# Transformer layer with sixteen-head attention and a routed feed-forward block

A Trainium2 kernel in raw Bass, and a series of changes to it. Each change is traced through the code, then its result is given.

The kernel treats 8 inputs of 16 heads as 64 head pairs with four query tiles each, 256 units in all. For a unit PE writes the scores of two heads to two PSUM banks, Vector takes the row maxima, Scalar the exponential, Pool the normalisation, and PE transposes the result for the product with the values. Units of pairs 1 to 62 go through `cycle(c)`, one program per engine, which also makes the query and key blocks of pair c + 1, a value block and, from c = 4, an output block; step loops run before and after. Operands are kept as high and low parts, and most products are three matmuls over `TERMS`. Counting semaphores such as `s_auxfull`, `s_exp`, `s_ptlo` and `s_pv` order the engines and hand each PSUM bank from its readers to its next writer.

## The inputs

The reference program's inputs, by name, type and shape:

~~~text
L0_attn_x: float32 [8, 512, 256]
L0_attn_gamma: float32 [256]
L0_attn_w_qkv: float32 [256, 3072]
L0_attn_w_out: float32 [1024, 256]
L0_ffn_router_w: float32 [256, 8]
L0_ffn_w1: float32 [256, 1024]
L0_ffn_b1: float32 [1024]
L0_ffn_w2: float32 [1024, 256]
L0_ffn_b2: float32 [256]
~~~

## The kernel

This version passes the check below. Parts that the changes do not touch are left out, as marked.

~~~python
from contextlib import ExitStack
import concourse.bass as bass
from concourse import mybir
F32 = mybir.dt.float32
F32R = mybir.dt.float32r
ALU = mybir.AluOpType
ACT = mybir.ActivationFunctionType
AX = mybir.AxisListType
P = 128
B, SEQ, D = 8, 512, 256
HEADS, DH = 16, 64
INNER = HEADS * DH
FF = 1024
EXPERTS = 8
TT = SEQ // P
KT = D // P
FT = FF // P
PAIRS = HEADS // 2
NPAIR = B * PAIRS
NHEAD = B * HEADS
NUNIT = 2 * NHEAD
SPB = 2 * HEADS
LN_EPS = 1e-5
RMS_EPS = 1e-12
LN_FLOOR = RMS_EPS ** 2 * LN_EPS / D
SCALE = DH ** -0.5
LN_SLOT = 13
LN_SLOTS = {5: 0, 7: 1, 9: 2, 11: 3, 13: 10, 15: 6, 17: 8, 19: 9, 21: 13}
LAST_LN_SLOT = NUNIT
SPLIT_STEP = 13
FIRST_STEP = -10
LAST_STEP = NUNIT // 2 + 1
STEPS = NUNIT // 2
SPB_STEPS = SPB // 2
FIRST_SLOT = LN_SLOT - SPB
LAST_SLOT = NUNIT + 3
FIRST_CYCLE, LAST_CYCLE = 1, NPAIR - 2
CYCLES = range(FIRST_CYCLE, LAST_CYCLE + 1)
TERMS = ((0, 0), (1, 0), (0, 1))
ROW_HALVES = (slice(0, DH), slice(DH, 2 * DH))
UP_SLOT = NUNIT
TAIL_UPS = 4
QUAD = 32
WARM = {FIRST_STEP: 12}
PS_SCORE = (0, 2)
PS_PT = (4, 6)
PS_XT = ((0, 1), (7, 3))
PS_FIRST = {("xt", 0): 0, ("xt", 1): 7, ("k", 0): 4, ("q", 0): 6, ("q", 1): 4, ("k", 1): 5, ("v", 0, 0): 4, ("v", 0, 1): 5}
PS_Q_FIRST = 5
PS_UP = (0, 1)
PS_ROUTER = 2
PS_DOWN = (5, 6, 4, 7)
PS_LAST_OUT = (3, 1)
def odd_banks(step):
    return PS_PT[0] if (step + 1) // 2 % 2 else PS_PT[1]
def even_banks(step):
    return PS_PT[0] + PS_PT[1] - odd_banks(step)
def in_turn(cycle, banks, turned):
    return banks if cycle % 2 else turned
def score_banks(n):
    pair, tile = divmod(n, TT)
    if pair not in CYCLES:
        return PS_SCORE[n % 2]
    return (in_turn(pair, 0, 2), in_turn(pair, 4, 6), in_turn(pair, 6, 4), in_turn(pair, 2, 0))[tile]
def tile_banks(n):
    pair, tile = divmod(n, TT)
    cycle = pair + tile // 2
    if cycle not in CYCLES:
        return odd_banks((n + 3) // 2) if n % 2 else even_banks((n + 2) // 2)
    return (in_turn(cycle, 0, 2), in_turn(cycle, 4, 6), in_turn(cycle, 6, 4), in_turn(cycle, 0, 2))[tile]
def value_bank(pair, h):
    if pair + 1 in CYCLES:
        return in_turn(pair + 1, 6, 4) + h
    step = 2 * pair + 3
    return even_banks(step) if h else odd_banks(step) + 1
def cycle_blocks(cycle):
    query_key = in_turn(cycle, 2, 0)
    blocks = [(query_key, "q", cycle + 1), (query_key + 1, "k", cycle + 1),
              (in_turn(cycle, 4, 6), "v", (cycle + 1) // 2, (cycle + 1) % 2)]
    if cycle >= 4:
        blocks.append((in_turn(cycle, 5, 7), "out", (cycle - 4) // 2, cycle % 2))
    return blocks
def plan_aux():
    plan, index, bank_of = {}, {}, []
    for step in range(FIRST_STEP, LAST_STEP + 1):
        if step // 2 in CYCLES:
            for bank, *task in cycle_blocks(step // 2) if step % 2 == 0 else ():
# ... lines 88 to 113 left out
def layer_kernel(nc, x, gamma_cols, w_qkv, w_out, router_w, w1, b1_cols, w2, b2_rows, ident, out):
# ... lines 115 to 119 left out
    blocks_dram = nc.dram_tensor("blocks_scratch", (2 * B - 1, P, TT, D), F32, kind="Internal").ap()
    x1_dram = nc.dram_tensor("x1_scratch", (B, P, TT, D), F32, kind="Internal").ap()
# ... lines 122 to 126 left out
    with ExitStack() as ctx:
        def sb(name, shape, dt, scope=ctx):
            return scope.enter_context(nc.sbuf_tensor(name, shape, dt))
        def sem(name):
            return ctx.enter_context(nc.semaphore(name))
        ps = ctx.enter_context(nc.psum_tensor("ps", [P, 8, 512], F32))
# ... lines 133 to 155 left out
        QL, QH, KH, KL = range(4)
        nat = sb("nat", [P, 2, 4, SEQ], F32R)
        NPROB = 3
        prob = sb("prob", [P, NPROB, 1024], F32)
        NHALF = 3
# ... lines 161 to 167 left out
        NATT = 3
# ... lines 169 to 270 left out
        N_SPREAD = 16 * (P // QUAD)
        def by_group(x):
            return x.rearrange("p k (g q) -> p k g q", g=P // QUAD)
        def aux_bank(block_no):
            return bank_of[block_no]
        def done_no(*task):
            return other_tasks.index(task) + 1
# ... lines 278 to 283 left out
        N_CONST = 2
        N_CHUNKS = 12
# ... lines 286 to 304 left out
        POOL_CHUNKS = (0, 1, 2, 3, 4, 5, 6, 7, 8, 9)
        POOL_HI = (1, 2, 3, 4, 5, 6, 7, 8, 9)
        slot_of_chunks = {-4: [0], 1: [1], 3: [2], 5: [3], 9: [4], 13: [5], 17: [6], 21: [7]}
        slot_of_chunks.update({NUNIT - 7: [8], NUNIT - 2: [9]})
        HIDDEN_SLOTS = [UP_SLOT + 2, UP_SLOT + 3]
# ... lines 310 to 316 left out
        def weight_stage(i):
            whole = (wstage[:, :], xn[:, :, :].rearrange("p t d -> p (t d)"),
                     xin[:, :, :].rearrange("p t d -> p (t d)"))[stage_of[i]]
            if i >= 6:
                return whole
            if i % 2 == 0:
                return whole.rearrange("p (k c n) -> p k c n", k=KT, c=2)
            return whole[:, 0:KT * 2 * P].rearrange("p (k n) -> p k n", k=KT)
        def wait_weight_loaded(eng, i):
            eng.wait_ge(s_wload[stage_of[i]], 16 * sum(loads_of[j] for j in range(i + 1) if stage_of[j] == stage_of[i]))
        def wait_weight_split(eng, i):
            if i in POOL_CHUNKS:
                eng.wait_ge(s_wlo_pool, POOL_CHUNKS.index(i) + 1)
            else:
                eng.wait_ge(s_wlo, i + 1 - sum(j < i for j in POOL_CHUNKS))
# ... lines 332 to 343 left out
        def ln_task(slot):
            if slot < FIRST_SLOT + SPB // 2:
                return (0, slot - FIRST_SLOT) if 0 <= slot - FIRST_SLOT < 9 else None
            b, rel = divmod(slot, SPB)
            return (b + 1, LN_SLOTS[rel]) if rel in LN_SLOTS and 0 <= b < B else None
        def split_step(step):
            b, rel = divmod(step, SPB_STEPS)
            return b + 1 if rel == SPLIT_STEP + (b == B - 1) and 0 <= b < B else None
# ... lines 352 to 354 left out
        def pair_at(step):
            pair, odd = divmod(step - 3, 2)
            return pair if not odd and 0 <= pair < NPAIR else None
# ... lines 358 to 367 left out
        def cycle_task(kind, cycle):
            task = next((task for _, *task in cycle_blocks(cycle) if task[0] == kind), None)
            return task and (aux_index[tuple(task)], 0, *task)
        def cycle_slots(cycle, half):
            return range(4 * cycle + 2 * half, 4 * cycle + 2 * half + 2)
        def cycle_input(cycle):
            return cycle // (SPB // TT) + 1 if cycle % (SPB // TT) == SPLIT_STEP // 2 and cycle < LAST_CYCLE else None
        def odd_tiles(n):
            t, u = divmod(n, 2)
            return [[p[:, t % NHALF, :, u * P + r * DH:u * P + (r + 1) * DH] for p in pT] for r in range(2)]
# ... lines 378 to 382 left out
        def bank_blocks(bank):
            return ps[:, bank, :].rearrange("p (a q) -> p a q", a=2 * TT)
# ... lines 385 to 499 left out
        def _(pe):
            def products(dst, stationary, moving, first, last):
                for n, (i, j) in enumerate(TERMS):
                    ins = pe.matmul(dst, stationary[i], moving[j], start=first and n == 0,
                                    stop=last and n == len(TERMS) - 1)
                return ins
            def scores(n):
# ... lines 507 to 514 left out
                if pair in CYCLES and n > TT:
# ... lines 516 to 521 left out
                    elif tile == 2:
                        pe.wait_ge(s_ptlo, 2 * (n - TT) + 2)
                    else:
                        pe.wait_ge(s_aux, done_no("k", pair + 1))
                elif n == NUNIT - TT:
                    pe.wait_ge(s_exp, 2 * (n - 1) + 2)
                elif n == NUNIT - TT + 1:
                    pe.wait_ge(s_ptlo, 2 * (n - 5) + 2)
                elif n >= 2:
                    pe.wait_ge(s_exp, 2 * (n - 2) + 2)
                q0 = tile * P
                part = nat[:, pair % 2]
# ... lines 534 to 546 left out
            def transpose_prob(n):
                bank = tile_banks(n)
                pair, tile = divmod(n, TT)
                if n == 0:
                    pass
                elif n == 1:
                    pe.wait_ge(s_aux, done_no("v", 0, 1))
                elif pair + tile // 2 in CYCLES:
                    if n == 2:
                        pe.wait_ge(s_ptlo, 2 * (n - 2) + 2)
                    elif tile == 2 or tile == 0:
                        pe.wait_ge(s_ptlo, 2 * (n - 1) + 2)
                    elif tile == 3:
                        pe.wait_ge(s_exp, 2 * (TT * (pair + 1)) + 2)
                    else:
                        pe.wait_ge(s_aux, done_no(*cycle_task("v", pair)[2:]))
                        if cycle_task("out", pair):
                            pe.wait_ge(s_added, added_no(*cycle_task("out", pair)[3:]))
                elif n == NUNIT - 6:
                    pe.wait_ge(s_ptlo, 2 * (n - 1) + 2)
                elif n == NUNIT - 5:
                    pe.wait_ge(s_ptlo, 2 * (n - 1) + 2)
                elif n == NUNIT - 4:
                    pe.wait_ge(s_halves, 2 * (NPAIR - 3) + 2)
                    pe.wait_ge(s_added, added_no(NPAIR // 2 - 3, 1))
                elif n == NUNIT - 1:
                    pe.wait_ge(s_ptlo, 2 * (n - 1) + 2)
                else:
                    pe.wait_ge(s_ptlo, 2 * (n - 2) + 2)
                    pe.wait_ge(s_halves, 2 * (NPAIR - 2) + (1 if n % 2 else 2))
                for a in range(2 * TT):
                    if a % TT == 0:
                        pe.wait_ge(s_prob, 2 * n + a // TT + 1)
                    for r in range(2):
                        rows = slice(r * DH, (r + 1) * DH)
                        ins = pe.transpose(ps[:, bank + r, a * DH:(a + 1) * DH],
                                           prob[rows, n % NPROB, a * P:(a + 1) * P], identity[rows, rows])
                        if a == 2 * TT - 1:
                            ins.then_inc(s_pt, 1)
            def weighted_values(pair):
                quad = pair // 2
                pe.wait_ge(s_aux, done_no("v", quad, 1))
                for h in range(2):
                    pe.wait_ge(s_ptlo, 2 * min(TT * pair + TT + h, NUNIT))
                    if pair == NPAIR - 1:
                        pe.wait_ge(s_added, added_no(NPAIR // 2 - 2, 1))
                    for part in range(2):
                        for k in range(TT):
                            ins = pe.matmul(ps[:, value_bank(pair, h), :], vbuf[:, quad % 2, k, pair % 2 * 2 + h, :],
                                            pT[part][:, halves_of(pair)[0], h * TT + k, :],
                                            start=part == 0 and k == 0, stop=part == 1 and k == TT - 1)
                    ins.then_inc(s_pv, 1)
            def values_begin(pair):
                pe.wait_ge(s_aux, done_no("v", pair // 2, 1))
                pe.wait_ge(s_ptlo, 2 * (TT * pair + TT - 1) + 2)
                pe.wait_ge(s_exp, 2 * (TT * (pair + 1) + 2) + 2)
                values_half(pair, 0, s_pv_first)
            def values_end(pair):
                pe.wait_ge(s_pv_first, 2 * pair + 2)
                values_half(pair, 1, s_pv)
            def values_half(pair, phase, done):
                for part in range(2):
                    for k in range(TT):
# ... lines 610 to 617 left out
                                ins.then_inc(done, 1)
            def query_key_begin(pair):
                if pair == FIRST_CYCLE + 1:
                    pe.wait_ge(s_exp, 2 * TT * FIRST_CYCLE)
                else:
                    pe.wait_ge(s_ptlo, 2 * (TT * (pair - 2)) + 2)
                if pair in (2, 4, 6):
                    wait_weight_split(pe, pair - 2)
                query_key_half(pair, 0, s_qk_first)
            def query_key_end(pair):
                pe.wait_ge(s_qk_first, 2 * (pair - FIRST_CYCLE - 1) + 2)
                query_key_half(pair, 1, s_auxfull)
            def query_key_half(pair, phase, done):
                banks = [aux_bank(aux_index[(kind, pair)]) for kind in "qk"]
                for k in range(KT):
                    if pair % PAIRS == 0 and phase == 0:
                        pe.wait_ge(s_xlo, KT * (pair // PAIRS - 1) + k + 1)
                    for term, (i, j) in enumerate(TERMS):
                        for r in range(2):
                            what = r ^ phase
                            base = what * INNER + pair % PAIRS * P
                            ins = pe.matmul(ps[:, banks[what], :], wqkv[i][ROW_HALVES[r], k, base:base + P],
                                            xT[j][ROW_HALVES[r], k, :],
                                            start=phase == 0 and k == 0 and term == 0,
                                            stop=phase == 1 and k == KT - 1 and term == len(TERMS) - 1)
                            if k == KT - 1 and term == len(TERMS) - 1:
                                ins.then_inc(done, 1)
            def first_product(dst, base, queries):
                halves_in = 1 if queries.stop <= SEQ // 2 else 2
                for i, j in ((0, 0), (0, 1), (1, 0)):
# ... lines 648 to 655 left out
                return ins
            def aux(step, block_no, place, kind, *args):
                tile = 2 * step - 3
                same_bank = [task for task in other_tasks
                             if aux_index[task] < block_no and aux_bank(aux_index[task]) == aux_bank(block_no)]
                if step // 2 in CYCLES:
                    pe.wait_ge(s_exp, 2 * (2 * step + 1) + (1 if kind == "v" else 2))
                elif step == STEPS - 2:
                    pe.wait_ge(s_halves, 2 * (NPAIR - 3) + 2)
                elif place in (1, 3) and 0 <= tile < NUNIT:
                    pe.wait_ge(s_ptlo, 2 * tile + (1 if place == 1 else 2))
                elif same_bank:
                    pe.wait_ge(s_aux, done_no(*same_bank[-1]))
# ... lines 669 to 677 left out
                elif kind in "qk":
# ... lines 679 to 682 left out
                    if pair == 0 and kind == "q":
                        first_product(ps[:, PS_Q_FIRST, 0:P], base, slice(0, P)).then_inc(s_q_first_full, 1)
                        ins = first_product(bank[:, P:], base, slice(P, SEQ))
                    elif pair == 0:
# ... lines 687 to 705 left out
                elif kind == "out":
# ... lines 707 to 710 left out
                    for i in range(2):
                        for pair in (2 * quarter, 2 * quarter + 1):
                            ins = products(bank[:, i * D:(i + 1) * D],
                                           [a[:, pair % NATT, pair_tokens(pair, 2 * part + i)] for a in attT],
                                           [w[:, pair % PAIRS, :] for w in wout], pair % 2 == 0, pair % 2 == 1)
                ins.then_inc(s_auxfull, 1)
            def last_outs():
                pe.wait_ge(s_gelu, FT)
                pe.wait_ge(s_att, NPAIR)
                for block_no, _, _, _, part in last_out:
                    for i in range(2):
                        for pair in (NPAIR - 2, NPAIR - 1):
                            ins = products(ps[:, aux_bank(block_no), i * D:(i + 1) * D],
                                           [a[:, pair % NATT, pair_tokens(pair, 2 * part + i)] for a in attT],
                                           [w[:, pair % PAIRS, :] for w in wout], pair % 2 == 0, pair % 2 == 1)
                    ins.then_inc(s_auxfull, 1)
            def wait_x2_split(c):
                if c == 0:
                    pe.wait_ge(s_xlo, KT * B)
                else:
                    pe.wait_ge(s_fxtlo, c)
            def route(c):
                wait_x2_split(c)
                if c >= 1:
                    pe.wait_ge(s_flt, c)
                else:
                    pe.wait_ge(s_exp, 2 * NUNIT)
                for k in range(KT):
                    for part in range(2):
# ... lines 740 to 743 left out
            def up(c, f):
                n = c * FT + f
                if n == 0:
                    wait_x2_split(0)
                    wait_weight_split(pe, 9)
                    pe.wait_ge(s_exp, 2 * NUNIT - 2)
                if n >= 2:
                    pe.wait_ge(s_gelu, n - 1)
# ... lines 752 to 782 left out
            SCORE_TILES = {1: (4,), STEPS - 1: (NUNIT - 1,)}
            def cycle(c):
# ... lines 785 to 789 left out
                transpose_prob(TT * c - 2)
                query_key_begin(c + 1)
                scores(TT * c + 1)
                query_key_end(c + 1)
                scores(TT * c + 2)
                transpose_prob(TT * c - 1)
                aux(2 * c, *cycle_task("v", c))
                if cycle_task("out", c):
                    aux(2 * c, *cycle_task("out", c))
                scores(TT * c + 3)
                transpose_prob(TT * c)
                values_begin(c - 1)
                transpose_prob(TT * c + 1)
                if c == LAST_CYCLE:
                    values_end(c - 1)
            pe.wait_ge(s_warm, 1)
# ... lines 806 to 840 left out
            for c in range(B):
# ... lines 842 to 845 left out
                if c == 0:
                    wait_weight_split(pe, N_CHUNKS - 1)
                    pe.wait_ge(s_added, added_no(NPAIR // 2 - 2, 1))
                    pe.wait_ge(s_halves, STEPS)
                down(c, 0)
                down(c, 1)
# ... lines 852 to 858 left out
        def _(act):
            def aux_hi(block_no, place, kind, *args):
                if kind == "out":
                    return
                if (kind, *args) == ("q", 0):
                    act.wait_ge(s_q_first_full, 1)
                elif kind == "q" and args[0] > FIRST_CYCLE:
                    act.wait_ge(s_auxfull, aux_index[("k", args[0])] + 1)
                else:
                    act.wait_ge(s_auxfull, block_no + 1)
                bank = ps[:, aux_bank(block_no), :]
                if kind == "xt":
                    tokens = slice(args[0] * SEQ // 2, (args[0] + 1) * SEQ // 2)
                    act.wait_ge(s_gain, 1)
                    for k in range(KT):
                        act.activation(xT[0][:, k, tokens], ps[:, PS_XT[args[0]][k], tokens], ACT.Copy, scale=gain[:, k:k + 1])\
                            .then_inc(s_xt_hi, 1)
                    return
                elif kind == "q":
                    pair, = args
                    if pair >= 2:
                        act.wait_ge(s_score, 2 * TT * (pair - 1))
                    start = P if pair == 0 else 0
                    if start:
                        act.activation(nat[:, 0, QH, 0:start], ps[:, PS_Q_FIRST, 0:start], ACT.Copy, scale=SCALE)\
                            .then_inc(s_q_first_hi, 1)
                        first_weights(2)
                        act.wait_ge(s_auxfull, block_no + 1)
                    ins = act.activation(nat[:, pair % 2, QH, start:], bank[:, start:], ACT.Copy, scale=SCALE)
                elif kind == "k":
                    pair, = args
                    ins = act.activation(nat[:, pair % 2, KH, :], bank, ACT.Copy)
                elif kind == "v":
                    quad, part = args
                    if part == 0 and quad >= 2:
                        act.wait_ge(s_pv, 4 * (quad - 1))
                    for t in range(2):
                        ins = act.activation(v_slots(quad, 2 * part + t)[:, :, 0::3, :],
                                             bank[:, t * D:(t + 1) * D].rearrange("p (g h d) -> p g h d", g=2, h=2),
                                             ACT.Copy)
                ins.then_inc(s_auxhi, 1)
            def x2_hi(c):
                act.wait_ge(s_spread, N_SPREAD * (B + c))
                act.activation(by_group(f_xT[0][c % 2]), xn_turned, ACT.Copy).then_inc(s_fxthi, 1)
            def transposed_hi(n):
                t = n // 2
                act.wait_ge(s_pt, 2 * n + 2)
                if n % 2 == 0:
                    if t >= NHALF:
                        act.wait_ge(s_pv, 2 * ((t - NHALF) // 2) + 2)
                    act.activation(even_tile(n)[0], two_bank_blocks(tile_banks(n)), ACT.Copy).then_inc(s_pthi, 2)
                    return
                for r in range(2):
                    act.activation(odd_tiles(n)[r][0], bank_blocks(tile_banks(n) + r), ACT.Copy).then_inc(s_pthi, 1)
            def exp(n, parts=(0, 1)):
                act.wait_ge(s_max, n + 1)
                if n >= NPROB:
                    act.wait_ge(s_pt, 2 * (n - NPROB) + 2)
                for j in parts:
                    act.activation(prob[:, n % NPROB, j * SEQ:(j + 1) * SEQ],
                                   ps[:, score_banks(n) + j, :], ACT.Exp,
                                   bias=negmax[:, n % 4, j:j + 1], accum_out=rowsum[:, n % 4, j:j + 1])\
                        .then_inc(s_exp, 1)
            def copy_halves(pair, h):
                act.wait_ge(s_pv, 2 * pair + (2 if pair + 1 in CYCLES else h + 1))
                if h == 0 and pair >= 1:
                    act.wait_ge(s_merge, 64 * pair)
                act.activation(halves_out[:, h, :], ps[:, value_bank(pair, h), :], ACT.Copy).then_inc(s_halves, 1)
            def gelu(n):
                act.wait_ge(s_up, n + 1)
                if n >= 3:
# ... lines 930 to 935 left out
            def split_weights(slot):
                for g in {FIRST_SLOT + 2: (0,), -7: (1,)}.get(slot, ()):
                    first_weights(g)
                for i in weight_slots(slot):
                    if i not in POOL_HI:
                        split_weight(i)
            def split_weight(i):
                wait_weight_loaded(act, i)
                act.activation(weight_chunk(i)[1][0], weight_stage(i), ACT.Copy).then_inc(s_whi, 1)
            def cycle(c):
                transposed_hi(TT * c - 3)
                if c > FIRST_CYCLE:
                    copy_halves(c - 2, 0)
                    copy_halves(c - 2, 1)
                transposed_hi(TT * c - 2)
                exp(TT * c)
                exp(TT * c + 1)
                aux_hi(*cycle_task("q", c))
                aux_hi(*cycle_task("k", c))
                transposed_hi(TT * c - 1)
                exp(TT * c + 2)
                aux_hi(*cycle_task("v", c))
                transposed_hi(TT * c)
                exp(TT * c + 3)
            for step in range(FIRST_STEP, LAST_STEP + 1):
                if step // 2 in CYCLES:
# ... lines 962 to 965 left out
                    if step == 1 and block_of_aux[2:] == ("v", 0, 0):
                        transposed_hi(0)
                        exp(2)
                    aux_hi(*block_of_aux)
                if step == 1:
                    exp(3)
                if step != STEPS - 2 and pair_at(step - 1) is not None:
                    copy_halves(pair_at(step - 1), 1)
                if 0 <= 2 * step - 3 < NUNIT:
                    transposed_hi(2 * step - 3)
                if step == STEPS - 2:
                    copy_halves(LAST_CYCLE - 1, 0)
                    copy_halves(LAST_CYCLE - 1, 1)
                if 0 <= 2 * step - 2 < NUNIT and step != 1:
                    transposed_hi(2 * step - 2)
                split_weights(2 * step)
                if step == LAST_STEP:
                    split_weight(10)
                if 0 <= 2 * step < NUNIT and step != 1:
# ... lines 985 to 1015 left out
        def _(pool):
            pool.memset(halves[:, :], -0.5).then_inc(s_half, 1)
            pool.wait_ge(s_half, 1)
            def powers(n, tiles=slice(0, TT)):
                pool.wait_ge(s_var, n + 1)
                pool.tensor_tensor(ln_scale[:, tiles], ln_var[:, tiles], halves[:, tiles], ALU.pow).then_inc(s_pow, 1)
            def first_lo(g):
                pool.wait_ge(s_first_hi, g + 1)
                pool.tensor_tensor(first_parts[g][1], first_stage[g], first_parts[g][0], ALU.subtract)\
                    .then_inc(s_first_lo_pool, 1)
            def times(dst, src, scalar):
                return pool.tensor_scalar(dst, src, scalar, 1.0, ALU.mult, ALU.mult)
            def hidden_hi(n):
                c, f = divmod(n, FT)
                pool.wait_ge(s_gelu, n + 1)
                if c == 0 and f in (0, TT):
                    pool.wait_ge(s_pv, 2 * NPAIR - 2 if f == 0 else 2 * NPAIR)
                if c >= 1 and f == 0:
                    pool.wait_ge(s_down, 2 * c)
                pool.tensor_scalar(hidden(0, f), f_h[n % 3], 1.0, 1.0, ALU.mult, ALU.mult)\
                    .then_inc(s_hhi, 1)
            def split_weight(i):
                hi_part, lo_part = weight_chunk(i)[1]
                if i in POOL_HI:
                    wait_weight_loaded(pool, i)
                    if i >= 8:
                        pool.wait_ge(s_auxfull, aux_index[("k", NPAIR - 1)] + 1)
                    times(hi_part, weight_stage(i), 1.0).then_inc(s_whi, 1)
                pool.wait_ge(s_whi, i + 1)
                pool.tensor_tensor(lo_part, weight_stage(i), hi_part, ALU.subtract).then_inc(s_wlo_pool, 1)
            def normalise_prob(n):
                pool.wait_ge(s_inv, n + 1)
                for j in range(2):
                    p = prob[:, n % NPROB, j * SEQ:(j + 1) * SEQ]
                    times(p, p, rowinv[:, n % 4, j:j + 1]).then_inc(s_prob, 1)
            def attention_out(pair):
                pool.wait_ge(s_merge, 64 * (pair + 1))
                pool.tensor_tensor(att_hi_v[:, :], att_hi_v[:, :], att_lo_v[:, :], ALU.add).then_inc(s_head, 1)
                pool.wait_ge(s_head, pair + 1)
                if pair >= NATT:
                    pool.wait_ge(s_auxfull, aux_index[("out", (pair - NATT) // 2, 1)] + 1)
                times(attT[0][:, pair % NATT, :], att_hi_v[:, :], 1.0).then_inc(s_atthi, 1)
                pool.wait_ge(s_atthi, pair + 1)
                pool.tensor_tensor(attT[1][:, pair % NATT, :], att_hi_v[:, :], attT[0][:, pair % NATT, :],
                                   ALU.subtract).then_inc(s_att, 1)
            def input_hi(m):
                pool.wait_ge(s_spread, N_SPREAD * m)
                pool.wait_ge(s_auxfull, aux_index[("v", 4 * m - 1, 1)] + 1)
                for k in range(KT):
                    times(by_group(xT[0])[:, k], xn_turned[:, k], gain[:, k:k + 1] if m < B else 1.0).then_inc(s_xhi, 1)
            def cycle(c):
                normalise_prob(TT * c - 1)
                for slot in range(TT * (c - 1), TT * c):
# ... lines 1069 to 1084 left out
            for step in range(FIRST_STEP, LAST_STEP + 1):
# ... lines 1086 to 1088 left out
                    continue
                if step == -4:
                    first_lo(1)
                    first_lo(2)
                if 0 <= 2 * step - 1 < NUNIT:
                    normalise_prob(2 * step - 1)
                task = ln_task(2 * step - 1)
                if 2 * step - 1 == LAST_LN_SLOT + 1:
                    powers(B + 2)
                elif task == (0, 4):
                    powers(0, slice(0, 2))
                    powers(1, slice(2, TT))
                    pool.wait_ge(s_const, 16 * N_CONST)
                    pool.tensor_scalar(gain[:, :], gamma_sb[:, :], 1.0, 1.0, ALU.add, ALU.mult).then_inc(s_gain, 1)
                    pool.wait_ge(s_xn_first, TT)
                    first_lo(0)
                elif task and task[0] and task[1] == 3:
                    powers(task[0] + 1)
                if 0 <= 2 * step < NUNIT:
                    normalise_prob(2 * step)
                if step == STEPS - 2:
                    attention_out(LAST_CYCLE - 1)
                if step == STEPS - 1:
                    input_hi(B)
                    split_weight(9)
                if pair_at(step - 1) is not None and step == STEPS:
                    attention_out(pair_at(step - 1))
                for slot in (2 * step, 2 * step + 1):
                    for i in weight_slots(slot):
                        if i in POOL_CHUNKS and i < 8:
                            split_weight(i)
                    if slot in HIDDEN_SLOTS:
                        hidden_hi(HIDDEN_SLOTS.index(slot))
            for c in range(B):
                for f in range(len(HIDDEN_SLOTS) if c == 0 else 0, FT):
                    hidden_hi(c * FT + f)
                if c == 0:
                    pool.wait_ge(s_hlo, FT)
                    attention_out(NPAIR - 1)
                if c + 2 < B:
                    powers(B + c + 3)
        @block.vector
        def _(dve):
# ... lines 1132 to 1137 left out
            def statistics_step(src, t, first, last, variance, op):
                ins = dve.bn_stats(ln_stats[:, t, :], src)
                if t == last:
# ... lines 1141 to 1144 left out
                    tiles = slice(first, last + 1)
                    dve.tensor_scalar(ln_var[:, tiles], ln_mv[:, tiles, 1], variance, None, op).then_inc(s_var, 1)
            def attention_statistics(src, t, first, last):
                statistics_step(src, t, first, last, LN_FLOOR, ALU.max)
# ... lines 1149 to 1153 left out
            def lo(dst, full, hi, scale=None):
                if scale is None:
                    return dve.tensor_tensor(dst, full, hi, ALU.subtract)
                return dve.scalar_tensor_tensor(dst, full, scale, hi, ALU.mult, ALU.subtract)
            def aux_done(block_no, place, kind, *args):
                bank = ps[:, aux_bank(block_no), :]
                if kind == "out":
                    quarter, part = args
                    dve.wait_ge(s_auxfull, block_no + 1)
                    if quarter % 4 == 0:
                        dve.wait_ge(s_xres, 16 * (quarter // 4 + 1))
                    else:
                        dve.wait_ge(s_added, added_no(quarter - 1, part))
                    tiles = slice(2 * part, 2 * part + 2)
                    dve.tensor_tensor(xres[:, tiles, :], bank.rearrange("p (t d) -> p t d", t=2), xres[:, tiles, :],
                                      ALU.add).then_inc(s_added, 1)
                    return
                if (kind, *args) == ("q", 0):
                    dve.wait_ge(s_q_first_hi, 1)
                    lo(nat[:, 0, QL, 0:P], ps[:, PS_Q_FIRST, 0:P], nat[:, 0, QH, 0:P], SCALE).then_inc(s_q_first, 1)
                if kind == "xt":
                    dve.wait_ge(s_gain, 1)
                    tokens = slice(args[0] * SEQ // 2, (args[0] + 1) * SEQ // 2)
                    for k in range(KT):
                        dve.wait_ge(s_xt_hi, KT * args[0] + k + 1)
                        lo(xT[1][:, k, tokens], ps[:, PS_XT[args[0]][k], tokens], xT[0][:, k, tokens], gain[:, k:k + 1])\
                            .then_inc(s_xt_lo, 1)
                    return
                dve.wait_ge(s_auxhi, done_no(kind, *args))
                if kind == "q":
                    part = nat[:, args[0] % 2]
                    start = P if args[0] == 0 else 0
                    ins = lo(part[:, QL, start:], bank[:, start:], part[:, QH, start:], SCALE)
                elif kind == "k":
                    part = nat[:, args[0] % 2]
                    ins = lo(part[:, KL, :], bank, part[:, KH, :])
                else:
                    quad, part = args
                    for t in range(2):
                        slots = v_slots(quad, 2 * part + t)
                        ins = lo(slots[:, :, 1:3, :],
                                 bank[:, t * D:(t + 1) * D].rearrange("p (g h d) -> p g h d", g=2, h=2),
                                 slots[:, :, 0::3, :])
                ins.then_inc(s_aux, 1)
            def wait_input(m):
                dve.wait_ge(s_x, 16 * (P // QUAD) * m)
            def turn_input(half):
                places = slice(2 * half, 2 * half + 2)
                dve.transpose(xblocks[:, places, :].rearrange("p c n -> p (c n)"),
                              xn[:, places, :].rearrange("p c n -> p (c n)")).then_inc(s_blocks, 1)
            def input_lo(m, k):
                dve.wait_ge(s_xhi, KT * (m - 1) + k + 1)
                lo(by_group(xT[1])[:, k], xn_turned[:, k], by_group(xT[0])[:, k], gain[:, k:k + 1] if m < B else None)\
                    .then_inc(s_xlo, 1)
            def ffn_stats(c, t):
                if t == 0:
                    wait_input(B + c)
                statistics_step(xin[:, t, :], t, 0, TT - 1, LN_EPS, ALU.add)
            def ffn_normalise(c):
                dve.wait_ge(s_pow, B + c + 2)
# ... lines 1214 to 1217 left out
            def ffn_split(c):
                dve.wait_ge(s_fxthi, c)
                lo(by_group(f_xT[1][c % 2]), xn_turned, by_group(f_xT[0][c % 2])).then_inc(s_fxtlo, 1)
            def transposed_lo(n):
                if n % 2 == 0:
                    hi_part, lo_part = even_tile(n)
                    dve.wait_ge(s_pthi, 2 * n + 2)
                    lo(lo_part, two_bank_blocks(tile_banks(n)), hi_part).then_inc(s_ptlo, 2)
                    return
                for r in range(2):
                    hi_part, lo_part = odd_tiles(n)[r]
                    dve.wait_ge(s_pthi, 2 * n + r + 1)
                    lo(lo_part, bank_blocks(tile_banks(n) + r), hi_part).then_inc(s_ptlo, 1)
            def row_max(n):
                dve.wait_ge(s_score, 2 * n + 2)
                dve.tensor_reduce(negmax[:, n % 4, :], ps[:, score_banks(n):score_banks(n) + 2, :],
                                  AX.X, ALU.max, negate=True).then_inc(s_max, 1)
            def row_inverse(n):
                dve.wait_ge(s_exp, 2 * n + 2)
                dve.reciprocal(rowinv[:, n % 4, :], rowsum[:, n % 4, :]).then_inc(s_inv, 1)
            def hidden_lo(n):
# ... lines 1239 to 1244 left out
            def slot_tasks(slot):
                if slot == LAST_LN_SLOT:
                    for t in range(TT):
                        ffn_stats(1, t)
                if slot == LAST_LN_SLOT + 2:
                    ffn_normalise(1)
                if slot == LAST_LN_SLOT + 3:
                    turn_input(0)
                    turn_input(1)
                if slot in HIDDEN_SLOTS:
                    hidden_lo(HIDDEN_SLOTS.index(slot))
                task = ln_task(slot)
                if task:
                    b, step = task
                    xb = xin[:, :, :]
                    if step == 0 and 1 <= b < B:
                        wait_input(b)
                    if step < 4 and b == 0:
                        dve.wait_ge(s_x_first[step], 16)
                    if step < 4 and b == B:
                        ffn_stats(0, step)
                    elif step < 4 and b >= 1:
                        attention_statistics(xb[:, step, :], step, 0, TT - 1)
                    elif step < 4:
                        attention_statistics(xb[:, step, :], step, step // 2 * 2, step // 2 * 2 + 1)
                    elif step == 10 and b == B:
                        dve.wait_ge(s_router, 16 * (KT + 1))
                        link(dve.tensor_copy(rw_parts[:, :, 0:EXPERTS], rw_sb[:, :, :]))
                        link(lo(rw_parts[:, :, EXPERTS:], rw_sb[:, :, :], rw_parts[:, :, 0:EXPERTS]))
                    elif step in (9, 13) and b >= 1:
                        dve.wait_ge(s_xn, b)
                        turn_input((step - 9) // 4)
                    elif step in (6, 8):
                        dve.wait_ge(s_pow, (step - 6) // 2 + 1 if b == 0 else b + 2)
                        if step == 6 and b == 1:
                            wait_weight_split(dve, 3)
                        for t in (step - 6, step - 5):
                            ins = normalise_by_block(t) if b else normalise(xn[:, t, :], xb[:, t, :], t)
                            if b == 0:
                                ins.then_inc(s_xn_first, 1)
                        if step == 8 and b >= 1:
                            ins.then_inc(s_xn, 1)
            def cycle(c):
                if c == FIRST_CYCLE:
                    row_max(TT * c)
                row_inverse(TT * c - 1)
                transposed_lo(TT * c - 3)
                if cycle_input(c - 1):
                    input_lo(cycle_input(c - 1), 1)
                if c > FIRST_CYCLE:
                    row_max(TT * c)
                for slot in cycle_slots(c, 0):
                    slot_tasks(slot)
                transposed_lo(TT * c - 2)
                row_max(TT * c + 1)
                row_inverse(TT * c)
                for slot in cycle_slots(c, 1):
                    slot_tasks(slot)
                row_max(TT * c + 2)
                row_inverse(TT * c + 1)
                aux_done(*cycle_task("q", c))
                aux_done(*cycle_task("k", c))
                transposed_lo(TT * c - 1)
                if cycle_task("out", c):
                    aux_done(*cycle_task("out", c))
                row_max(TT * c + 3)
                aux_done(*cycle_task("v", c))
                row_inverse(TT * c + 2)
                transposed_lo(TT * c)
                if cycle_input(c):
                    input_lo(cycle_input(c), 0)
            for step in range(FIRST_STEP, LAST_STEP + 2):
                if step // 2 in CYCLES:
                    if step % 2 == 0:
                        cycle(step // 2)
                    continue
                if 0 <= 2 * step - 1 < NUNIT and step < STEPS - 1:
# ... lines 1322 to 1330 left out
                else:
# ... lines 1332 to 1334 left out
                        row_inverse(2 * step - 1)
                    if step == STEPS - 1:
                        row_max(2 * step)
                    if 0 <= 2 * step - 3 < NUNIT:
                        transposed_lo(2 * step - 3)
                    if step == STEPS:
                        for k in range(KT):
                            input_lo(B, k)
                    if 0 <= 2 * step < NUNIT and step < STEPS - 1:
                        row_max(2 * step)
                    if step % 2 == 0 and 0 <= 2 * step + 1 < NUNIT:
                        row_max(2 * step + 1)
                    if 0 <= 2 * step - 2 < NUNIT:
                        transposed_lo(2 * step - 2)
# ... lines 1349 to 1455 left out
def kernel(**inputs):
# ... lines 1457 to 1474 left out
    args = [nc.dram_tensor(k, v.shape, mybir.dt.from_np(v.dtype), kind="ExternalInput").ap()
            for k, v in arrays.items()]
    out = nc.dram_tensor("out_y", (B, SEQ, D), F32, kind="ExternalOutput").ap()
# ... lines 1478 to 1481 left out
~~~

## The check

Each version is built for the chip and then run in the instruction-level simulator with its race detector on. The run must end, and the outputs must be finite and agree with the reference within bounds. A version can fail by a data race (a PSUM bank conflict among them), a semaphore race, a deadlock, NaN or inf, wrong values, a read of memory that it has not written, or a refusal by the build. The simulator fills memory that was never written with NaN and refuses most reads of bytes that still belong to an earlier tile.

## Change 1, to the kernel above

This one passes the check and is taken as given; a later change starts from it.

~~~diff
--- before.py
+++ after.py
@@ -25,7 +25,7 @@
 LN_FLOOR = RMS_EPS ** 2 * LN_EPS / D
 SCALE = DH ** -0.5
 LN_SLOT = 13
-LN_SLOTS = {5: 0, 7: 1, 9: 2, 11: 3, 13: 10, 15: 6, 17: 8, 19: 9, 21: 13}
+LN_SLOTS = {6: 0, 7: 1, 10: 2, 11: 3, 14: 6, 15: 10, 18: 8, 22: 9, 23: 13}
 LAST_LN_SLOT = NUNIT
 SPLIT_STEP = 13
 FIRST_STEP = -10
@@ -552,9 +552,7 @@
                 elif n == 1:
                     pe.wait_ge(s_aux, done_no("v", 0, 1))
                 elif pair + tile // 2 in CYCLES:
-                    if n == 2:
-                        pe.wait_ge(s_ptlo, 2 * (n - 2) + 2)
-                    elif tile == 2 or tile == 0:
+                    if tile == 2 or tile == 0:
                         pe.wait_ge(s_ptlo, 2 * (n - 1) + 2)
                     elif tile == 3:
                         pe.wait_ge(s_exp, 2 * (TT * (pair + 1)) + 2)
@@ -621,6 +619,8 @@
                     pe.wait_ge(s_exp, 2 * TT * FIRST_CYCLE)
                 else:
                     pe.wait_ge(s_ptlo, 2 * (TT * (pair - 2)) + 2)
+                if pair % PAIRS == 0:
+                    pe.wait_ge(s_xlo, pair // PAIRS)
                 if pair in (2, 4, 6):
                     wait_weight_split(pe, pair - 2)
                 query_key_half(pair, 0, s_qk_first)
@@ -630,8 +630,6 @@
             def query_key_half(pair, phase, done):
                 banks = [aux_bank(aux_index[(kind, pair)]) for kind in "qk"]
                 for k in range(KT):
-                    if pair % PAIRS == 0 and phase == 0:
-                        pe.wait_ge(s_xlo, KT * (pair // PAIRS - 1) + k + 1)
                     for term, (i, j) in enumerate(TERMS):
                         for r in range(2):
                             what = r ^ phase
@@ -726,7 +724,7 @@
                     ins.then_inc(s_auxfull, 1)
             def wait_x2_split(c):
                 if c == 0:
-                    pe.wait_ge(s_xlo, KT * B)
+                    pe.wait_ge(s_xlo, B)
                 else:
                     pe.wait_ge(s_fxtlo, c)
             def route(c):
@@ -910,11 +908,11 @@
                     return
                 for r in range(2):
                     act.activation(odd_tiles(n)[r][0], bank_blocks(tile_banks(n) + r), ACT.Copy).then_inc(s_pthi, 1)
-            def exp(n, parts=(0, 1)):
+            def exp(n):
                 act.wait_ge(s_max, n + 1)
                 if n >= NPROB:
                     act.wait_ge(s_pt, 2 * (n - NPROB) + 2)
-                for j in parts:
+                for j in range(2):
                     act.activation(prob[:, n % NPROB, j * SEQ:(j + 1) * SEQ],
                                    ps[:, score_banks(n) + j, :], ACT.Exp,
                                    bias=negmax[:, n % 4, j:j + 1], accum_out=rowsum[:, n % 4, j:j + 1])\
@@ -969,13 +967,12 @@
                     aux_hi(*block_of_aux)
                 if step == 1:
                     exp(3)
-                if step != STEPS - 2 and pair_at(step - 1) is not None:
+                if step == STEPS - 2:
+                    copy_halves(LAST_CYCLE - 1, 0)
+                if pair_at(step - 1) is not None:
                     copy_halves(pair_at(step - 1), 1)
                 if 0 <= 2 * step - 3 < NUNIT:
                     transposed_hi(2 * step - 3)
-                if step == STEPS - 2:
-                    copy_halves(LAST_CYCLE - 1, 0)
-                    copy_halves(LAST_CYCLE - 1, 1)
                 if 0 <= 2 * step - 2 < NUNIT and step != 1:
                     transposed_hi(2 * step - 2)
                 split_weights(2 * step)
@@ -1201,10 +1198,11 @@
                 places = slice(2 * half, 2 * half + 2)
                 dve.transpose(xblocks[:, places, :].rearrange("p c n -> p (c n)"),
                               xn[:, places, :].rearrange("p c n -> p (c n)")).then_inc(s_blocks, 1)
-            def input_lo(m, k):
-                dve.wait_ge(s_xhi, KT * (m - 1) + k + 1)
-                lo(by_group(xT[1])[:, k], xn_turned[:, k], by_group(xT[0])[:, k], gain[:, k:k + 1] if m < B else None)\
-                    .then_inc(s_xlo, 1)
+            def input_lo(m):
+                for k in range(KT):
+                    dve.wait_ge(s_xhi, KT * (m - 1) + k + 1)
+                    ins = lo(by_group(xT[1])[:, k], xn_turned[:, k], by_group(xT[0])[:, k], gain[:, k:k + 1] if m < B else None)
+                ins.then_inc(s_xlo, 1)
             def ffn_stats(c, t):
                 if t == 0:
                     wait_input(B + c)
@@ -1285,34 +1283,29 @@
                         if step == 8 and b >= 1:
                             ins.then_inc(s_xn, 1)
             def cycle(c):
-                if c == FIRST_CYCLE:
-                    row_max(TT * c)
                 row_inverse(TT * c - 1)
                 transposed_lo(TT * c - 3)
-                if cycle_input(c - 1):
-                    input_lo(cycle_input(c - 1), 1)
-                if c > FIRST_CYCLE:
-                    row_max(TT * c)
+                row_max(TT * c)
                 for slot in cycle_slots(c, 0):
                     slot_tasks(slot)
                 transposed_lo(TT * c - 2)
                 row_max(TT * c + 1)
                 row_inverse(TT * c)
+                row_max(TT * c + 2)
                 for slot in cycle_slots(c, 1):
                     slot_tasks(slot)
-                row_max(TT * c + 2)
                 row_inverse(TT * c + 1)
                 aux_done(*cycle_task("q", c))
                 aux_done(*cycle_task("k", c))
                 transposed_lo(TT * c - 1)
                 if cycle_task("out", c):
                     aux_done(*cycle_task("out", c))
+                aux_done(*cycle_task("v", c))
                 row_max(TT * c + 3)
-                aux_done(*cycle_task("v", c))
                 row_inverse(TT * c + 2)
                 transposed_lo(TT * c)
                 if cycle_input(c):
-                    input_lo(cycle_input(c), 0)
+                    input_lo(cycle_input(c))
             for step in range(FIRST_STEP, LAST_STEP + 2):
                 if step // 2 in CYCLES:
                     if step % 2 == 0:
@@ -1338,8 +1331,7 @@
                     if 0 <= 2 * step - 3 < NUNIT:
                         transposed_lo(2 * step - 3)
                     if step == STEPS:
-                        for k in range(KT):
-                            input_lo(B, k)
+                        input_lo(B)
                     if 0 <= 2 * step < NUNIT and step < STEPS - 1:
                         row_max(2 * step)
                     if step % 2 == 0 and 0 <= 2 * step + 1 < NUNIT:
~~~

## Change 2, on top of change 1

This one passes the check and is taken as given; a later change starts from it.

~~~diff
--- before.py
+++ after.py
@@ -1036,7 +1036,7 @@
                 if i in POOL_HI:
                     wait_weight_loaded(pool, i)
                     if i >= 8:
-                        pool.wait_ge(s_auxfull, aux_index[("k", NPAIR - 1)] + 1)
+                        pool.wait_ge(s_auxfull, aux_index[("qk"[i - 8], NPAIR - 1)] + 1)
                     times(hi_part, weight_stage(i), 1.0).then_inc(s_whi, 1)
                 pool.wait_ge(s_whi, i + 1)
                 pool.tensor_tensor(lo_part, weight_stage(i), hi_part, ALU.subtract).then_inc(s_wlo_pool, 1)
@@ -1089,6 +1089,8 @@
                     first_lo(2)
                 if 0 <= 2 * step - 1 < NUNIT:
                     normalise_prob(2 * step - 1)
+                if pair_at(step - 2) is not None and step < STEPS:
+                    attention_out(pair_at(step - 2))
                 task = ln_task(2 * step - 1)
                 if 2 * step - 1 == LAST_LN_SLOT + 1:
                     powers(B + 2)
@@ -1101,13 +1103,12 @@
                     first_lo(0)
                 elif task and task[0] and task[1] == 3:
                     powers(task[0] + 1)
+                if step == STEPS - 2:
+                    split_weight(9)
+                if split_step(step):
+                    input_hi(split_step(step))
                 if 0 <= 2 * step < NUNIT:
                     normalise_prob(2 * step)
-                if step == STEPS - 2:
-                    attention_out(LAST_CYCLE - 1)
-                if step == STEPS - 1:
-                    input_hi(B)
-                    split_weight(9)
                 if pair_at(step - 1) is not None and step == STEPS:
                     attention_out(pair_at(step - 1))
                 for slot in (2 * step, 2 * step + 1):
~~~

## Change 3, on top of change 2

~~~diff
--- before.py
+++ after.py
@@ -860,8 +860,6 @@
                     return
                 if (kind, *args) == ("q", 0):
                     act.wait_ge(s_q_first_full, 1)
-                elif kind == "q" and args[0] > FIRST_CYCLE:
-                    act.wait_ge(s_auxfull, aux_index[("k", args[0])] + 1)
                 else:
                     act.wait_ge(s_auxfull, block_no + 1)
                 bank = ps[:, aux_bank(block_no), :]
@@ -918,7 +916,7 @@
                                    bias=negmax[:, n % 4, j:j + 1], accum_out=rowsum[:, n % 4, j:j + 1])\
                         .then_inc(s_exp, 1)
             def copy_halves(pair, h):
-                act.wait_ge(s_pv, 2 * pair + (2 if pair + 1 in CYCLES else h + 1))
+                act.wait_ge(s_pv, 2 * pair + h + 1)
                 if h == 0 and pair >= 1:
                     act.wait_ge(s_merge, 64 * pair)
                 act.activation(halves_out[:, h, :], ps[:, value_bank(pair, h), :], ACT.Copy).then_inc(s_halves, 1)
~~~

The change drops the query copy's wait on the "k" block in `aux_hi`, leaving the wait on its own block, and makes `copy_halves` wait for `2 * pair + h + 1` on `s_pv`. Two things are to be checked: whether `s_auxfull` at `block_no + 1` implies the query bank is complete after `query_key_half`, and whether the `s_pv` count implies `value_bank(pair, h)` is complete.

`query_key_half` runs `for r in range(2)` with `what = r ^ phase`. In phase 1, r = 0 closes `what` 1, the "k" bank, and r = 1 closes `what` 0, the "q" bank; each closing matmul raises `s_auxfull` by one. `cycle_blocks` lists "q" before "k", so `block_no + 1` for "q" is met by the first increment, which comes from the "k" bank. Matmuls complete in program order (the Trainium skill, "PSUM — Partial Sum Buffer"), so the "q" bank's closing matmul ends after that count.

The first case is pair 2 in cycle 1, with "q" in bank `in_turn(1, 2, 0)` = 2. The other guards are `s_score` at 8 and `exp(5)` ahead on Scalar; both rest on scores that PE issues before `query_key_end(2)`. Nothing orders Scalar's copy into `nat[:, pair % 2, QH, start:]` behind PE's last write of bank 2, and the two engines collide there.

For h = 0, `2 * pair + h + 1` counts one of the two `s_pv` increments of a pair and leaves a closing matmul uncovered. `if c > FIRST_CYCLE:` puts the first `copy_halves` in cycle 2, after the read above.

Verdict: it fails with a data race.

Result: the version failed with a data race.

~~~text
PsumBankConflict: PSUM bank conflict (core 0): Activation READ(ps) and the earlier PE WRITE(ps) both use PSUM bank 2, partitions 0-31, and nothing orders them: the earlier instruction is PE instruction #188 and engine Activation is only synchronized with PE instructions through #187. Two engines may not access one 2048-byte PSUM bank within the same 32-partition quadrant at the same time, reads included and whether or not their bytes overlap (here partitions 0-127 on PE and 0-127 on Activation): the bank is one single-ported RAM per partition and the hardware does not arbitrate. On trn2 the NEFF runs to completion and NRT reports TRAINIUM_NC_ERROR_TYPE_PSUM_COLLISION (NRT_EXEC_COMPLETED_WITH_ERR, code 1004), a colliding read can return corrupted data and a colliding Activation or DVE write is mostly dropped; measured for every pairing of a PE write, an Activation read or write and a DVE read or write in one block, clean across quadrants and across banks. Order the two with a semaphore wait, or put them on different banks. (neuron-cc's scheduler fences such pairs, in a pass concourse does not run; Tile serializes the accesses to each PSUM bank.)
[cut]
~~~

## Change 4, to the kernel above

~~~diff
--- before.py
+++ after.py
@@ -76,9 +76,9 @@
 def cycle_blocks(cycle):
     query_key = in_turn(cycle, 2, 0)
     blocks = [(query_key, "q", cycle + 1), (query_key + 1, "k", cycle + 1),
-              (in_turn(cycle, 4, 6), "v", (cycle + 1) // 2, (cycle + 1) % 2)]
+              (in_turn(cycle, 5, 7), "v", (cycle + 1) // 2, (cycle + 1) % 2)]
     if cycle >= 4:
-        blocks.append((in_turn(cycle, 5, 7), "out", (cycle - 4) // 2, cycle % 2))
+        blocks.insert(2, (in_turn(cycle, 4, 6), "out", (cycle - 4) // 2, cycle % 2))
     return blocks
 def plan_aux():
     plan, index, bank_of = {}, {}, []
@@ -659,7 +659,7 @@
                 same_bank = [task for task in other_tasks
                              if aux_index[task] < block_no and aux_bank(aux_index[task]) == aux_bank(block_no)]
                 if step // 2 in CYCLES:
-                    pe.wait_ge(s_exp, 2 * (2 * step + 1) + (1 if kind == "v" else 2))
+                    pe.wait_ge(s_exp, 2 * (2 * step + 1) + (1 if kind == "out" else 2))
                 elif step == STEPS - 2:
                     pe.wait_ge(s_halves, 2 * (NPAIR - 3) + 2)
                 elif place in (1, 3) and 0 <= tile < NUNIT:
@@ -793,9 +793,9 @@
                 query_key_end(c + 1)
                 scores(TT * c + 2)
                 transpose_prob(TT * c - 1)
-                aux(2 * c, *cycle_task("v", c))
                 if cycle_task("out", c):
                     aux(2 * c, *cycle_task("out", c))
+                aux(2 * c, *cycle_task("v", c))
                 scores(TT * c + 3)
                 transpose_prob(TT * c)
                 values_begin(c - 1)
~~~

The change swaps the PSUM banks of the "v" and "out" blocks in each cycle, issues "out" before "v", and swaps their `s_exp` counts to match. Two things are to be checked: whether each block's wait on `s_exp` covers the last read of the bank it now writes, and whether everything "out" waits for can happen before "v" raises `s_auxfull`.

Unit 4c + 1 has its scores in bank `in_turn(c, 4, 6)` and the one above. `exp` reads the lower bank first and lifts `s_exp` to 2 * (4c + 1) + 1, then the upper one for + 2; `row_max` read both earlier, since `exp` waits on `s_max`. "out" now takes the lower bank and waits for + 1, while "v" takes `in_turn(cycle, 5, 7)` and waits for + 2. Each count covers its bank's last read. The next writer, `transpose_prob(TT * c + 1)`, waits on `s_aux` for "v" and on `s_added` for "out".

`blocks.insert(2, ...)` lists q, k, out, v, the order in which PE issues them. "out" reads `attT` of pairs up to c - 3. `attention_out(c - 3)` waits for `s_merge` at 64 * (c - 2), which `copy_halves(c - 2, 0)` requires ahead of `exp(TT * c + 1)`, and for an "out" block of cycle c - 1 or earlier. The first printed call after the cycles is `attention_out(LAST_CYCLE - 1)`, so cycle `LAST_CYCLE` gets to pair c - 2, past what "out" reads. None of these counts comes from "v" of cycle c.

Verdict: it passes the check.

Result: the version passed the check.

## Change 5, to the kernel above

~~~diff
--- before.py
+++ after.py
@@ -35,6 +35,7 @@
 FIRST_SLOT = LN_SLOT - SPB
 LAST_SLOT = NUNIT + 3
 FIRST_CYCLE, LAST_CYCLE = 1, NPAIR - 2
+WHOLE_CYCLES = 3
 CYCLES = range(FIRST_CYCLE, LAST_CYCLE + 1)
 TERMS = ((0, 0), (1, 0), (0, 1))
 ROW_HALVES = (slice(0, DH), slice(DH, 2 * DH))
@@ -623,10 +624,22 @@
                     pe.wait_ge(s_ptlo, 2 * (TT * (pair - 2)) + 2)
                 if pair in (2, 4, 6):
                     wait_weight_split(pe, pair - 2)
-                query_key_half(pair, 0, s_qk_first)
+                if pair - 1 <= WHOLE_CYCLES:
+                    query_or_key("q", pair)
+                else:
+                    query_key_half(pair, 0, s_qk_first)
             def query_key_end(pair):
-                pe.wait_ge(s_qk_first, 2 * (pair - FIRST_CYCLE - 1) + 2)
-                query_key_half(pair, 1, s_auxfull)
+                if pair - 1 <= WHOLE_CYCLES:
+                    query_or_key("k", pair)
+                else:
+                    pe.wait_ge(s_qk_first, 2 * (pair - WHOLE_CYCLES - 2) + 2)
+                    query_key_half(pair, 1, s_auxfull)
+            def query_or_key(kind, pair):
+                base = (kind == "k") * INNER + pair % PAIRS * P
+                for k in range(KT):
+                    ins = products(ps[:, aux_bank(aux_index[(kind, pair)]), :], [w[:, k, base:base + P] for w in wqkv],
+                                   [v[:, k, :] for v in xT], k == 0, k == KT - 1)
+                ins.then_inc(s_auxfull, 1)
             def query_key_half(pair, phase, done):
                 banks = [aux_bank(aux_index[(kind, pair)]) for kind in "qk"]
                 for k in range(KT):
@@ -949,8 +962,11 @@
                     copy_halves(c - 2, 1)
                 transposed_hi(TT * c - 2)
                 exp(TT * c)
+                if c <= WHOLE_CYCLES:
+                    aux_hi(*cycle_task("q", c))
                 exp(TT * c + 1)
-                aux_hi(*cycle_task("q", c))
+                if c > WHOLE_CYCLES:
+                    aux_hi(*cycle_task("q", c))
                 aux_hi(*cycle_task("k", c))
                 transposed_hi(TT * c - 1)
                 exp(TT * c + 2)
@@ -1300,9 +1316,12 @@
                 row_inverse(TT * c)
                 for slot in cycle_slots(c, 1):
                     slot_tasks(slot)
+                if c <= WHOLE_CYCLES:
+                    aux_done(*cycle_task("q", c))
                 row_max(TT * c + 2)
                 row_inverse(TT * c + 1)
-                aux_done(*cycle_task("q", c))
+                if c > WHOLE_CYCLES:
+                    aux_done(*cycle_task("q", c))
                 aux_done(*cycle_task("k", c))
                 transposed_lo(TT * c - 1)
                 if cycle_task("out", c):
~~~

The change computes the query and key blocks whole in the first `WHOLE_CYCLES` cycles, moves the query copies earlier there, and rebases the `s_qk_first` count. Two things are to be checked: whether `aux_hi` for "q", with its wait on the "k" block, can complete before `exp(TT * c + 1)` runs, and whether the `s_qk_first` target matches the increments made by the remaining split pairs.

In cycles 1 to 3 PE issues `query_or_key("q", c + 1)`, `scores(TT * c + 1)`, then `query_or_key("k", c + 1)`, and the last has no wait of its own. `aux_hi` of "q" still asks for the "k" count, now the second increment in block order, so it needs only that those scores go through. `exp(TT * c + 1)` waits on `s_max`, and `row_max` of that unit waits on `s_score`, so the scores cannot need that `exp` or anything behind it on Scalar. What they need lies ahead of the moved copy. `s_score` at 8c counts units below 4c. Vector's `aux_done` of "q" waits on `s_auxhi`; `row_max(TT * c + 2)`, now behind it, feeds an `exp` that Scalar runs after the query copy.

`query_key_half(pair, 0, s_qk_first)` raises the count twice, once per r. Pairs 2, 3 and 4 satisfy `pair - 1 <= WHOLE_CYCLES` and raise nothing. The first split pair, 5, asks for 2 * (5 - 3 - 2) + 2 = 2, its own two. Pair 63 asks for 118, and pairs 5 to 63 are 59 pairs with two increments each.

Verdict: it passes the check.

Result: the version passed the check.
